# A change to a kernel

A Trainium2 kernel in raw Bass. Each change is traced through the code before it is run; then its result is given, and at the end why.

## The inputs

The reference program's inputs, by name, type and shape:

~~~text
dense_ctx: float32 [1024, 16]
ids: int32 [1024, 32]
tbl_0: float32 [125000, 32]
tbl_1: float32 [125000, 32]
tbl_2: float32 [125000, 32]
tbl_3: float32 [1250, 32]
tbl_4: float32 [1000, 32]
tbl_5: float32 [1000, 32]
tbl_6: float32 [1250, 32]
tbl_7: float32 [12500, 32]
tbl_8: float32 [1250, 32]
tbl_9: float32 [125000, 32]
tbl_10: float32 [1000, 32]
tbl_11: float32 [125000, 32]
tbl_12: float32 [1000, 32]
tbl_13: float32 [12500, 32]
tbl_14: float32 [1250, 32]
tbl_15: float32 [12500, 32]
tbl_16: float32 [12500, 32]
tbl_17: float32 [1250, 32]
tbl_18: float32 [1250, 32]
tbl_19: float32 [125000, 32]
tbl_20: float32 [125000, 32]
tbl_21: float32 [12500, 32]
tbl_22: float32 [12500, 32]
tbl_23: float32 [1250, 32]
tbl_24: float32 [1000, 32]
tbl_25: float32 [1000, 32]
tbl_26: float32 [12500, 32]
tbl_27: float32 [1250, 32]
tbl_28: float32 [1250, 32]
tbl_29: float32 [1000, 32]
tbl_30: float32 [1000, 32]
tbl_31: float32 [1250, 32]
W_top1: float32 [272, 512]
b_top1: float32 [512]
W_top2: float32 [512, 256]
b_top2: float32 [256]
W_top3: float32 [256, 1]
L0_rec_filter_0: float32 [1, 1024, 128]
L0_rec_filter_1: float32 [1, 4096, 128]
~~~

## The kernel

This version passes the check below. Parts that the changes do not touch are left out, as marked.

~~~python
from contextlib import ExitStack
import concourse.bass as bass
from concourse import mybir
F32 = mybir.dt.float32
F32R = mybir.dt.float32r
BF16 = mybir.dt.bfloat16
I32 = mybir.dt.int32
U32 = mybir.dt.uint32
ALU = mybir.AluOpType
ACT = mybir.ActivationFunctionType
AX = mybir.AxisListType
P = 128
FIELDS = 32
DIM = 32
BATCH = 1024
N1 = 128
N2 = 128
COLS = 512
B_TILE = COLS // DIM
TILES = BATCH // B_TILE
BLOCKS = BATCH // P
T_BLOCK = TILES // BLOCKS
PARTS = 3
XROWS = PARTS * FIELDS
H_CHUNK = 8
M_CHUNK = P // H_CHUNK
FORMS = FIELDS // H_CHUNK
TURNS = N1 // M_CHUNK
MG = TURNS // 2
GROUPS = 2 * FORMS
GCOLS = MG * COLS
S_CHUNK = P // FIELDS
SHIFTS = FIELDS // 2 // S_CHUNK
HALF = FIELDS // 2
KINDS = "PFPPPPFV"
LEAD = {"P": 5, "V": 5, "F": 1}
FULL = [g for g in range(GROUPS) if KINDS[g] == "F"]
SPLIT = [g for g in range(GROUPS) if KINDS[g] != "F"]
ON_POOL = [g for g in range(GROUPS) if KINDS[g] == "P"]
ON_DVE = [g for g in range(GROUPS) if KINDS[g] == "V"]
Z_RING = 3
HI_RING = 4
LO_RING = 3
POOL_CUTS = 1
MAKES = [sorted(((s + LEAD[KINDS[g]]) // GROUPS, g) for g in range(GROUPS)
                if (s + LEAD[KINDS[g]]) % GROUPS == g) for s in range(GROUPS)]
L1_AT = (3, 7)
ORDER = [made for step in MAKES for made in step]
AHEAD_OF = {g: ahead for ahead, g in ORDER}
FIRST = [g for ahead, g in ORDER if ahead]
LAST = [g for ahead, g in ORDER if not ahead]
MADE = FIRST + LAST
PAIRS = [MADE[2 * f:2 * f + 2] for f in range(FORMS)]
FORM_OF = [MADE.index(g) // 2 for g in range(GROUPS)]
HALF_OF = [MADE.index(g) % 2 for g in range(GROUPS)]
FORMS_AT = {0: (0, 2), 1: (0, 3), 2: (1, 0), 6: (1, 1)}
SELECTORS = FORMS + 1 + SHIFTS + 1
# ... lines 58 to 61 left out
CTX = 16
def ring_slot(parity, g, size):
    return (len(SPLIT) * parity + SPLIT.index(g)) % size
def slot_before(parity, g, size):
    at = len(SPLIT) * parity + SPLIT.index(g)
    back = next(n for n in range(1, 2 * len(SPLIT) + 1) if (at - n) % (2 * len(SPLIT)) % size == at % size)
    r = SPLIT.index(g) - back
    return -(r // len(SPLIT)), SPLIT[r % len(SPLIT)]
LAST_IN = sorted((max(g for g in SPLIT if ring_slot((TILES - 1) % 2, g, Z_RING) == n), n) for n in range(Z_RING))
T1_SLOT, T2_SLOT, H_SLOT = (n for _, n in LAST_IN)
def build_dlrm(nc, ctx_t, ids, tables, w_top1, b_top1, w_top2, b_top2, w_top3, filt0, filt0_t, filt1, selectors, out):
    es = ExitStack()
    with es:
        def sb(name, shape, dt):
            return es.enter_context(nc.sbuf_tensor(name, shape, dt))
        def sem(name):
            return es.enter_context(nc.semaphore(name))
        idx_now = sb("idx_now", [P, FIELDS], I32)
        emb = sb("emb", [P, FIELDS, DIM], F32)
        emb_t = sb("emb_t", [P, DIM, 32], F32)
        parts = sb("parts", [P, PARTS, 2, DIM, B_TILE], BF16)
        xs = sb("xs", [XROWS, 2 * T_BLOCK * COLS], BF16)
        sel = sb("sel", [XROWS, SELECTORS, P], BF16)
        rep = sb("rep", [P, COLS], F32)
        z1 = sb("z1", [P, MG, COLS], F32)
        z1_half = sb("z1_half", [3 * 32, COLS], F32)
        half_hl = sb("half_hl", [3 * 32, COLS], F32R)
        w0_lhh = sb("w0_lhh", [3 * 32, N1], F32R)
        w0 = sb("w0", [P, SHIFTS + 1, N1], F32)
        w1_hi = sb("w1_hi", [P, len(SPLIT), MG, N2], F32R)
        w1_lo = sb("w1_lo", [P, len(SPLIT), MG, N2], F32R)
        w1_full = sb("w1_full", [P, len(FULL), MG, N2], F32)
        prev = sb("prev", [P, 2, TURNS, COLS], F32)
        z = sb("z", [P, Z_RING + 1, GCOLS], F32)
        z_hi = sb("z_hi", [P, HI_RING, GCOLS], F32R)
        z_lo = sb("z_lo", [P, LO_RING, GCOLS], F32R)
        cur2 = sb("cur2", [P, DIM, B_TILE], F32)
        sums = sb("sums", [P, 2, BATCH], F32)
        ids_sb = sums[:, 1, BATCH - BLOCKS * FIELDS:BATCH].bitcast(I32).rearrange("p (k f) -> p k f", k=BLOCKS)
        w1_in_ring = z[:].rearrange("p r c -> p (r c)")[:, 0:len(SPLIT) * MG * N2]
        bias1 = sb("bias1", [P, TOP1 // P], F32)
        bias2 = sb("bias2", [P, TOP2 // P], F32)
        w3 = sb("w3", [P, TOP2 // P], F32)
        w0_t = z[:, Z_RING, 0:(SHIFTS + 1) * N1].rearrange("p (s n) -> p s n", n=N1)
        t1_w = z[:, T1_SLOT, 0:2 * TOP1].rearrange("p (k n) -> p k n", k=2)
        t1_wc = z[0:CTX, T1_SLOT, 2 * TOP1:3 * TOP1]
        t2_w = z[:, T2_SLOT, 0:4 * TOP2].rearrange("p (k n) -> p k n", k=4)
        ctx_sb = z[0:CTX, T2_SLOT, 4 * TOP2:4 * TOP2 + BATCH]
        hidden = [z[:, H_SLOT, :], z[:, Z_RING, :]]
        emb_tiles = emb_t[:].rearrange("p d (s b) -> p s d b", s=2)
        y = emb_t[0:1, :, :].rearrange("p d b -> p (d b)")
        ps = es.enter_context(nc.psum_tensor("ps", [P, 8, COLS], F32))
        X_BANK, S_BANK, ACC1, ACC2 = 0, 2, 4, 6
        ids_in = sem("ids_in")
        w0_in = sem("w0_in")
# ... lines 117 to 122 left out
        emb_taken = sem("emb_taken")
        part_ready = sem("part_ready")
        rest_ready = sem("rest_ready")
        parts_ready = sem("parts_ready")
        xs_first = sem("xs_first")
        xs_ready = sem("xs_ready")
        sel_ready = sem("sel_ready")
        w0_ready = sem("w0_ready")
        w1_hi_ready = sem("w1_hi_ready")
        w1_lo_ready = sem("w1_lo_ready")
        s_ready = sem("s_ready")
        rep_ready = sem("rep_ready")
        z1_ready = sem("z1_ready")
        half_hi = sem("half_hi")
        half_lo = sem("half_lo")
        w0_hi = sem("w0_hi")
        w0_lo = sem("w0_lo")
        l1_done = sem("l1_done")
        relu1_done = sem("relu1_done")
        sum1_done = sem("sum1_done")
# ... lines 143 to 150 left out
        cur2_free = sem("cur2_free")
# ... lines 152 to 154 left out
        TURN_DMAS = (2 * (MG - 1), 2 * (TURNS - MG))
        XS_DMAS = 4 * PARTS
        def spread_to(k):
            return 16 * XS_DMAS * k + 16 * (XS_DMAS - PARTS)
        def groups_to(t, g):
            return GROUPS * t + (g + 1)
        def made_to(t, g):
            if isinstance(t, int) and t == 0 and AHEAD_OF[g]:
                return FIRST.index(g) + 1
            if isinstance(t, int) and t == TILES - 1 and not AHEAD_OF[g]:
                return len(FIRST) + GROUPS * t + LAST.index(g) + 1
            return GROUPS * (t - AHEAD_OF[g]) + (len(FIRST) + ORDER.index((AHEAD_OF[g], g)) + 1)
        def rank(kind, t, g):
            return len(kind) * t + (kind.index(g) + 1)
        def z_slot(parity, g):
            return Z_RING if g in FULL else ring_slot(parity, g, Z_RING)
        def form_to(t, f):
            return FORMS * t + (f + 1)
        def reused(t, g, size):
            return not (isinstance(t, int) and slot_before(t % 2, g, size)[0] > t)
        def makes(t, parity, s):
            return [(t + ahead, g, parity ^ ahead) for ahead, g in MAKES[s]
                    if not (ahead and isinstance(t, int) and t == TILES - 1)]
        def at_start(t):
            return isinstance(t, int) and t == 0
        def every_tile(eng, tile):
            tile(0, 0, True)
            with eng.Fori(0, (TILES - 4) // 2) as i:
                tile(2 * i + 1, 1, True)
                tile(2 * i + 2, 0, True)
            tile(TILES - 3, 1, True)
            tile(TILES - 2, 0, False)
            tile(TILES - 1, 1, False)
        def every_tile_by_block(eng, tile):
            tile(0, 0, True)
            with eng.Fori(0, BLOCKS - 1) as k:
                tile(T_BLOCK * k + 1, 1, True)
                for part in range(PARTS):
                    tile(T_BLOCK * k + 2 + part, part % 2, True, k + 1, part)
                with eng.Fori(0, 2) as i:
                    tile(T_BLOCK * k + 2 * i + 5, 1, True)
                    tile(T_BLOCK * k + 2 * i + 6, 0, True)
            with eng.Fori(0, 2) as i:
                tile(TILES - T_BLOCK + 2 * i + 1, 1, True)
                tile(TILES - T_BLOCK + 2 * i + 2, 0, True)
            tile(TILES - 3, 1, True)
            tile(TILES - 2, 0, False)
            tile(TILES - 1, 1, False)
        block = es.enter_context(nc.Block())
        @block.sync
        def _(sp):
            sp.dma_start(ids_sb, ids.rearrange("(k p) f -> p k f", p=P)).then_inc(ids_in, 16)
            sp.dma_start(z[0:XROWS, 2, 0:SELECTORS * P], selectors).then_inc(sel_in, 16)
            sp.dma_start(w0[:], filt0).then_inc(w0_in, 16)
            sp.dma_start(w0_t, filt0_t).then_inc(w0_in, 16)
            sp.dma_start(w1_in_ring, filt1[:, 0:len(SPLIT) * MG * N2]).then_inc(w1_in, 16)
            for n in range(len(FULL)):
                sp.dma_start(w1_full[:, n, :, :].rearrange("p m n -> p (m n)"),
                             filt1[:, (len(SPLIT) + n) * MG * N2:(len(SPLIT) + n + 1) * MG * N2]).then_inc(small_in, 16)
            with nc.allow_non_contiguous_dma(reason="a few hundred bias and weight elements"):
                sp.dma_start(bias1[:], b_top1.rearrange("(c p) -> p c", p=P)).then_inc(small_in, 16)
                sp.dma_start(bias2[:], b_top2.rearrange("(c p) -> p c", p=P)).then_inc(small_in, 16)
                sp.dma_start(w3[:], w_top3.rearrange("(c p) o -> p (c o)", p=P)).then_inc(small_in, 16)
            def value(x):
                return x if isinstance(x, int) else sp.snap(x)
            def spread_parts(k):
                ready = value(k + 1)
                places = [value((k % 2) * (T_BLOCK * COLS) + q * 2 * COLS) for q in range(4)]
                sp.wait_ge(parts_ready, ready)
                for q, at in enumerate(places):
                    for part in range(PARTS):
                        sp.dma_start(xs[part * FIELDS:(part + 1) * FIELDS, bass.ds(at, 2 * COLS)],
                                     parts[q * 32:(q + 1) * 32, part, :, :, :].rearrange("p s d b -> p (s d b)")
                                     ).then_inc(xs_first if isinstance(k, int) and q == 0 else xs_ready, 16)
            def turn_prev(t, parity):
                ready = value(t + 1)
                sp.wait_ge(relu1_done, ready)
                for turn in range(1, TURNS):
                    cut = P - turn * M_CHUNK
                    done = turned[parity][turn // MG]
                    sp.dma_start(prev[0:cut, parity, turn, :],
                                 prev[turn * M_CHUNK:P, parity, 0, :]).then_inc(done, 16)
                    sp.dma_start(prev[cut:P, parity, turn, :],
                                 prev[0:turn * M_CHUNK, parity, 0, :]).then_inc(done, 16)
            spread_parts(0)
            turn_prev(0, 0)
            turn_prev(1, 1)
            def tile(t, parity, more, block=None, part=None):
                if not at_start(t) and not (isinstance(t, int) and t == TILES - 1):
                    turn_prev(t + 1, 1 - parity)
                if part == PARTS - 1:
                    spread_parts(block)
            every_tile_by_block(sp, tile)
            for g, _ in LAST_IN[:2]:
                if g in ON_POOL:
                    sp.wait_ge(lo_pool, rank(ON_POOL, TILES - 1, g))
                else:
                    sp.wait_ge(lo_dve, rank(ON_DVE, TILES - 1, g))
            sp.dma_start(t1_w, w_top1[0:2 * P, :].rearrange("(k p) n -> p k n", p=P)).then_inc(tower_in, 16)
            sp.dma_start(t1_wc, w_top1[2 * P:2 * P + CTX, :]).then_inc(tower_in, 16)
            sp.dma_start(ctx_sb, ctx_t).then_inc(tower_in, 16)
            sp.dma_start(t2_w, w_top2.rearrange("(k p) n -> p k n", p=P)).then_inc(tower_in, 16)
            sp.wait_ge(t_act, 14)
            sp.dma_start(out.rearrange("b o -> o b"), y).then_inc(y_out, 16)
            sp.wait_ge(y_out, 16)
        @block.gpsimd
        def _(pool):
            def gather(k, fields, idx):
                for f in fields:
                    nc.gpsimd.indirect_dma_start(
                        emb[:, f, :], None, tables[f],
                        bass.IndirectOffsetOnAxis(idx[:, f:f + 1].bitcast(U32), 0)).then_inc(gathered, 16)
            pool.wait_ge(ids_in, 16)
            gather(0, range(FIELDS), ids_sb[:, 0, :])
# ... lines 269 to 272 left out
            def low_part(t, g, parity):
                if g not in ON_POOL:
                    return
                pool.wait_ge(hi_ready, rank(SPLIT, t, g))
                back, used = slot_before(parity, g, LO_RING)
                if reused(t, g, LO_RING):
                    pool.wait_ge(mm_done, groups_to(t - back, used))
                for n in range(POOL_CUTS):
                    c = slice(n * GCOLS // POOL_CUTS, (n + 1) * GCOLS // POOL_CUTS)
                    last = nc.gpsimd.tensor_tensor(z_lo[:, ring_slot(parity, g, LO_RING), c],
                                                   z[:, z_slot(parity, g), c],
                                                   z_hi[:, ring_slot(parity, g, HI_RING), c].bitcast(F32),
                                                   ALU.subtract)
                last.then_inc(lo_pool, 1)
            for g in FIRST:
                low_part(0, g, 0)
            def tile(t, parity, k=None, fields=()):
                left = list(fields)
                for s in range(GROUPS):
                    for made in makes(t, parity, s):
                        low_part(*made)
                        if left and made[1] in ON_POOL:
                            gather(k, [left.pop(0)], idx_now)
                if left:
                    gather(k, left, idx_now)
            shares = [5, 5, 5, 5, 5, 4, 3, 0]
            by_tile = [range(sum(shares[:n]), sum(shares[:n + 1])) for n in range(T_BLOCK)]
            def half_before(k):
                for n in range(2):
                    tile(T_BLOCK * k + n + 1, (n + 1) % 2, k + 1, by_tile[6 + n])
            def half_after(k, more):
                if more:
                    pool.wait_ge(gathered, 16 * FIELDS * (k + 2))
                    nc.gpsimd.tensor_copy(idx_now[:], ids_sb[:, bass.ds(k + 2, 1), :].rearrange(
                        "p o f -> p (o f)")).then_inc(idx_ready, 1)
                    pool.wait_ge(idx_ready, k + 2)
                    pool.wait_ge(emb_taken, k + 2)
                for n in range(6):
                    tile(T_BLOCK * k + n + 3, (n + 1) % 2, k + 2, by_tile[n] if more else ())
# ... lines 312 to 322 left out
        def _(act):
            act.wait_ge(sel_in, 16)
            nc.scalar.activation(sel[:].rearrange("p k n -> p (k n)"), z[0:XROWS, 2, 0:SELECTORS * P],
                                 ACT.Copy).then_inc(sel_ready, 1)
            act.wait_ge(w0_ready, 1)
            nc.scalar.activation(w0_lhh[:], w0[0:96, SHIFTS, :], ACT.Copy).then_inc(w0_hi, 1)
            act.wait_ge(w1_in, 16)
            nc.scalar.activation(w1_hi[:].rearrange("p g m n -> p (g m n)"), w1_in_ring,
                                 ACT.Copy).then_inc(w1_hi_ready, 1)
            act.wait_ge(w1_hi_ready, 1)
            act.sem_inc(acc2_free, 2)
            def take_rep(t, first=False):
                act.wait_ge(s_ready, 4 * t + 1)
                if not first:
                    act.wait_ge(z1_ready, 3 * t)
                nc.scalar.activation(rep[:], ps[:, S_BANK, :], ACT.Copy).then_inc(rep_ready, 1)
            def relu1(t, parity, first=False):
                act.wait_ge(l1_done, t + 1)
                if not first:
                    act.wait_ge(z_ready, made_to(t - 2, LAST[-1]))
                    for half in range(2):
                        act.wait_ge(turned[parity][half], 16 * TURN_DMAS[half] * (t // 2))
                    act.wait_ge(sum1_done, t - 1)
                nc.scalar.activation(prev[:, parity, 0, :], ps[:, ACC1 + parity, :], ACT.Relu).then_inc(relu1_done, 1)
            def relu2(t, parity):
                act.wait_ge(mm_done, GROUPS * (t + 1))
                act.wait_ge(cur2_free, t + 1)
                nc.scalar.activation(cur2[:].rearrange("p d b -> p (d b)"), ps[:, ACC2 + parity, :],
                                     ACT.Relu).then_inc(acc2_free, 1)
            def high_part(t, g, parity):
                if g not in SPLIT:
                    return
                act.wait_ge(z_ready, made_to(t, g))
                back, used = slot_before(parity, g, HI_RING)
                if reused(t, g, HI_RING):
                    act.wait_ge(mm_done, groups_to(t - back, used))
                nc.scalar.activation(z_hi[:, ring_slot(parity, g, HI_RING), :], z[:, z_slot(parity, g), :],
                                     ACT.Copy).then_inc(hi_ready, 1)
            def high_half(t, first=False):
                act.wait_ge(z1_ready, 3 * t + 3)
                if not first:
                    act.wait_ge(l1_done, t)
                nc.scalar.activation(half_hl[:], z1_half[:], ACT.Copy).then_inc(half_hi, 1)
            def cast_part(k, part):
                if part == 0:
                    act.wait_ge(emb_taken, k + 1)
                    if not isinstance(k, int):
                        act.wait_ge(xs_ready, spread_to(k - 1))
                else:
                    act.wait_ge(rest_ready, 2 * k + part)
                nc.scalar.activation(parts[:, part, :, :, :], emb_tiles, ACT.Copy).then_inc(
                    parts_ready if part == PARTS - 1 else part_ready, 1)
            for part in range(PARTS):
                cast_part(0, part)
            for t in range(2):
                take_rep(t, t == 0)
                if t == 1:
                    high_part(0, FIRST[0], 0)
                high_half(t, t == 0)
                relu1(t, t, True)
            for g in FIRST[1:]:
                high_part(0, g, 0)
            def tile(t, parity, more, block=None, part=None):
                for s in range(GROUPS):
                    if block is not None and s == 3:
                        cast_part(block, part)
                    if s == 0 and not at_start(t) and not (isinstance(t, int) and t == TILES - 1):
                        relu1(t + 1, 1 - parity)
                    if more and s == 0:
                        take_rep(t + 2)
                    if s == 1 and not at_start(t):
                        relu2(t - 1, 1 - parity)
                    for made in makes(t, parity, s):
                        high_part(*made)
                    if more and s == 4:
                        high_half(t + 2)
            every_tile_by_block(act, tile)
            relu2(TILES - 1, 1)
            act.wait_ge(small_in, 16 * (3 + len(FULL)))
            act.wait_ge(mm_done, GROUPS * TILES)
            for half in range(2):
                for o in range(4):
                    act.wait_ge(t_mm, 4 * half + o + 1)
                    nc.scalar.activation(hidden[half][:, o * COLS:(o + 1) * COLS], ps[:, 4 * half + o, :],
                                         ACT.Relu, bias=bias1[:, o:o + 1]).then_inc(t_act, 1)
            for half in range(2):
                for o in range(2):
                    act.wait_ge(t_mm, 8 + 2 * half + o + 1)
                    nc.scalar.activation(z1[:, 2 * half + o, :], ps[:, 2 * half + o, :],
                                         ACT.Relu, bias=bias2[:, o:o + 1]).then_inc(t_act, 1)
            for half in range(2):
                act.wait_ge(t_mm, 12 + half + 1)
                nc.scalar.activation(y[0:1, half * COLS:(half + 1) * COLS], ps[0:1, 4 + half, :],
                                     ACT.Copy).then_inc(t_act, 1)
        @block.vector
        def _(dve):
            def take_emb(k):
                dve.wait_ge(gathered, 16 * FIELDS * (k + 1))
                if not isinstance(k, int):
                    dve.wait_ge(parts_ready, k)
                nc.vector.transpose(emb_t[:], emb[:].rearrange("p h d -> p d h")).then_inc(emb_taken, 1)
            def take_rest(k, part):
                dve.wait_ge(part_ready, 2 * k + part + 1)
                nc.vector.tensor_tensor(emb_tiles, emb_tiles, parts[:, part, :, :, :],
                                        ALU.subtract).then_inc(rest_ready, 1)
            def z1_part(t, n, first=False):
                dve.wait_ge(s_ready, 4 * t + 2 + n)
                if n == 0:
                    dve.wait_ge(rep_ready, t + 1)
                    if not first:
                        dve.wait_ge(l1_done, t)
                if n < 2:
                    nc.vector.tensor_tensor(z1[:, 2 * n:2 * n + 2, :], ps[:, S_BANK:S_BANK + 2, :],
                                            rep[:, None, :].to_broadcast([P, 2, COLS]), ALU.mult).then_inc(z1_ready, 1)
                else:
                    nc.vector.tensor_tensor(z1_half[:], ps[0:96, S_BANK, :], rep[0:96, :],
                                            ALU.mult).then_inc(z1_ready, 1)
            def sum1(t, parity):
                dve.wait_ge(relu1_done, t + 1)
                nc.vector.tensor_reduce(sums[:, 0, bass.ds(B_TILE * t, B_TILE)],
                                        prev[:, parity, 0, :].rearrange("p (d b) -> p b d", d=DIM),
                                        AX.X, ALU.add).then_inc(sum1_done, 1)
            def sum2(t):
                dve.wait_ge(acc2_free, t + 3)
                nc.vector.tensor_reduce(sums[:, 1, bass.ds(B_TILE * t, B_TILE)],
                                        cur2[:].rearrange("p d b -> p b d"), AX.X, ALU.add).then_inc(cur2_free, 1)
            def product(t, g, parity):
                half = HALF_OF[g]
                dve.wait_ge(x_ready, form_to(t, FORM_OF[g]))
                if g in FIRST[:2]:
                    dve.wait_ge(turned[parity][half], 16 * TURN_DMAS[half] * (t // 2 + 1))
                if g in FULL:
                    n = FULL.index(g) - 1
                    if n >= 0 or not at_start(t):
                        dve.wait_ge(mm_done, groups_to(t, FULL[n]) if n >= 0 else groups_to(t - 1, FULL[n]))
                elif reused(t, g, Z_RING):
                    back, used = slot_before(parity, g, Z_RING)
                    if used in ON_POOL:
                        dve.wait_ge(lo_pool, rank(ON_POOL, t - back, used))
                    else:
                        dve.wait_ge(lo_dve, rank(ON_DVE, t - back, used))
                nc.vector.tensor_tensor(z[:, z_slot(parity, g), :].rearrange("p (m c) -> p m c", m=MG),
                                        ps[:, X_BANK + FORM_OF[g] % 2, None, :].to_broadcast([P, MG, COLS]),
                                        prev[:, parity, half * MG:(half + 1) * MG, :], ALU.mult).then_inc(z_ready, 1)
            def low_part(t, g, parity):
                if g not in ON_DVE:
                    return
                dve.wait_ge(hi_ready, rank(SPLIT, t, g))
                back, used = slot_before(parity, g, LO_RING)
                if reused(t, g, LO_RING):
                    dve.wait_ge(mm_done, groups_to(t - back, used))
                nc.vector.tensor_tensor(z_lo[:, ring_slot(parity, g, LO_RING), :], z[:, z_slot(parity, g), :],
                                        z_hi[:, ring_slot(parity, g, HI_RING), :].bitcast(F32),
                                        ALU.subtract).then_inc(lo_dve, 1)
            def low_half(t):
                dve.wait_ge(half_hi, t + 1)
                nc.vector.tensor_tensor(half_hl[64:96, :], z1_half[64:96, :], half_hl[64:96, :].bitcast(F32),
                                        ALU.subtract).then_inc(half_lo, 1)
            nc.vector.memset(cur2[:], 0.0).then_inc(cur2_free, 1)
            dve.wait_ge(w0_in, 32)
            nc.vector.tensor_tensor(w0[:], w0[:], w0_t, ALU.add).then_inc(w0_ready, 1)
            dve.wait_ge(w0_hi, 1)
            nc.vector.tensor_tensor(w0_lhh[0:32, :], w0[0:32, SHIFTS, :], w0_lhh[0:32, :].bitcast(F32),
                                    ALU.subtract).then_inc(w0_lo, 1)
            dve.wait_ge(w1_hi_ready, 1)
            nc.vector.tensor_tensor(w1_lo[:].rearrange("p g m n -> p (g m n)"), w1_in_ring,
                                    w1_hi[:].rearrange("p g m n -> p (g m n)").bitcast(F32),
                                    ALU.subtract).then_inc(w1_lo_ready, 1)
            dve.wait_ge(w1_lo_ready, 1)
            dve.wait_ge(sel_ready, 1)
            take_emb(0)
            take_rest(0, 0)
            take_rest(0, 1)
            for t in range(2):
                for n in range(3):
                    if t == 1 and n == 2:
                        product(0, FIRST[0], 0)
                    z1_part(t, n, t == 0)
                low_half(t)
                if t == 0:
                    sum1(0, 0)
            def lows(pending, made):
                for one in pending:
                    low_part(*one)
                return [one for one in made if one[1] in ON_DVE]
            assert all(g in ON_POOL for g in FIRST)
            for g in FIRST[1:]:
                product(0, g, 0)
            def tile(t, parity, more, block=None, part=None):
                pending = []
                for s in range(GROUPS):
                    if block is not None and s == 2:
                        take_emb(block) if part == 0 else take_rest(block, part - 1)
                    if more and 1 <= s <= 3:
                        z1_part(t + 2, s - 1)
                    if s == 2 and not (isinstance(t, int) and t == TILES - 1):
                        sum1(t + 1, 1 - parity)
                    if s == 4 and not at_start(t):
                        sum2(t - 1)
                    made = makes(t, parity, s)
                    for one in made:
                        product(*one)
                    if made:
                        pending = lows(pending, made)
                    if more and s == 6:
                        low_half(t + 2)
                lows(pending, [])
# ... lines 530 to 532 left out
        def _(pe):
            def columns(t):
                return xs[:, bass.ds((t % (2 * T_BLOCK)) * COLS, COLS)]
            def spread(bank, form, t):
                return nc.tensor.matmul(ps[:, bank, :], sel[:, form, :], columns(t), start=True, stop=True)
            def l1_piece(t, n, first=False):
                if n == 0:
                    if isinstance(t, int) and t < 2:
                        pe.wait_ge(xs_first, 16 * PARTS)
                    else:
                        pe.wait_ge(xs_ready, spread_to(t // T_BLOCK))
                    if not first:
                        pe.wait_ge(z1_ready, 3 * t)
                    spread(S_BANK, FORMS, t).then_inc(s_ready, 1)
                elif n == 1:
                    pe.wait_ge(rep_ready, t + 1)
                    spread(S_BANK, FORMS + 1, t)
                    spread(S_BANK + 1, FORMS + 2, t).then_inc(s_ready, 1)
                elif n == 2:
                    pe.wait_ge(z1_ready, 3 * t + 1)
                    spread(S_BANK, FORMS + 3, t)
                    spread(S_BANK + 1, FORMS + 4, t).then_inc(s_ready, 1)
                else:
                    pe.wait_ge(z1_ready, 3 * t + 2)
                    spread(S_BANK, FORMS + 5, t).then_inc(s_ready, 1)
            def l1_matmuls(t, parity, n, first=False):
                if n == 0:
                    pe.wait_ge(z1_ready, 3 * t + 2)
                    if not first:
                        pe.wait_ge(relu1_done, t - 1)
                acc = ps[:, ACC1 + parity, :]
                for s in (2 * n, 2 * n + 1):
                    nc.tensor.matmul(acc, w0[:, s, :], z1[:, s, :], start=(s == 0), stop=False)
                if n == 1:
                    pe.wait_ge(half_lo, t + 1)
                    nc.tensor.matmul(acc, w0_lhh[:], half_hl[:], start=False, stop=True).then_inc(l1_done, 1)
            def x_form(t, f):
                if f >= 2:
                    pe.wait_ge(z_ready, made_to(t, PAIRS[f - 2][1]))
                elif not at_start(t):
                    pe.wait_ge(z_ready, made_to(t - 1, PAIRS[f + 2][1]))
                spread(X_BANK + f % 2, f, t).then_inc(x_ready, 1)
            def group(t, g, parity):
                acc = ps[:, ACC2 + parity, :]
                if g in FULL:
                    pe.wait_ge(z_ready, made_to(t, g))
                    for m in range(MG):
                        last = nc.tensor.matmul(acc, w1_full[:, FULL.index(g), m, :],
                                                z[:, Z_RING, m * COLS:(m + 1) * COLS],
                                                start=(g == 0 and m == 0), stop=(g == GROUPS - 1 and m == MG - 1))
                else:
                    hi = z_hi[:, ring_slot(parity, g, HI_RING), :]
                    lo = z_lo[:, ring_slot(parity, g, LO_RING), :]
                    pe.wait_ge(hi_ready, rank(SPLIT, t, g))
                    for m in range(MG):
                        c = slice(m * COLS, (m + 1) * COLS)
                        nc.tensor.matmul(acc, w1_lo[:, SPLIT.index(g), m, :], hi[:, c], start=(g == 0 and m == 0), stop=False)
                        nc.tensor.matmul(acc, w1_hi[:, SPLIT.index(g), m, :], hi[:, c], start=False, stop=False)
                    if g in ON_POOL:
                        pe.wait_ge(lo_pool, rank(ON_POOL, t, g))
                    else:
                        pe.wait_ge(lo_dve, rank(ON_DVE, t, g))
                    for m in range(MG):
                        c = slice(m * COLS, (m + 1) * COLS)
                        last = nc.tensor.matmul(acc, w1_hi[:, SPLIT.index(g), m, :], lo[:, c], start=False,
                                                stop=(g == GROUPS - 1 and m == MG - 1))
                last.then_inc(mm_done, 1)
            pe.wait_ge(sel_ready, 1)
            pe.wait_ge(w0_ready, 1)
            pe.wait_ge(w0_lo, 1)
            for t in range(2):
                for n in range(4):
                    l1_piece(t, n, t == 0)
# ... lines 606 to 609 left out
                l1_matmuls(t, t, 1, True)
            pe.wait_ge(w1_lo_ready, 1)
            pe.wait_ge(small_in, 16 * (3 + len(FULL)))
            def tile(t, parity, more):
                pe.wait_ge(acc2_free, t + 1)
                for g in range(GROUPS):
                    if more and g < 4:
                        l1_piece(t + 2, g)
                    if g in FORMS_AT:
                        ahead, f = FORMS_AT[g]
                        if not (ahead and isinstance(t, int) and t == TILES - 1):
                            x_form(t + ahead, f)
                    group(t, g, parity)
                    if more and g in L1_AT:
                        l1_matmuls(t + 2, parity, L1_AT.index(g))
            every_tile(pe, tile)
            pe.wait_ge(tower_in, 64)
            pe.wait_ge(z_ready, GROUPS * TILES)
            for half in range(2):
                c = slice(half * COLS, (half + 1) * COLS)
                pe.wait_ge(cur2_free, TILES - 31 if half == 0 else TILES + 1)
                for o in range(4):
                    n = slice(o * P, (o + 1) * P)
                    acc = ps[:, 4 * half + o, :]
                    nc.tensor.matmul(acc, t1_wc[:, n], ctx_sb[:, c], start=True, stop=False)
                    nc.tensor.matmul(acc, t1_w[:, 0, n], sums[:, 0, c], start=False, stop=False)
                    nc.tensor.matmul(acc, t1_w[:, 1, n], sums[:, 1, c], start=False, stop=True).then_inc(t_mm, 1)
            for half in range(2):
                pe.wait_ge(t_act, 4 * (half + 1))
                for o in range(2):
                    for k in range(4):
# ... lines 641 to 643 left out
            for half in range(2):
                pe.wait_ge(t_act, 8 + 2 * (half + 1))
                for k in range(2):
                    last = nc.tensor.matmul(ps[0:1, 4 + half, :], w3[:, k:k + 1], z1[:, 2 * half + k, :],
                                            start=(k == 0), stop=(k == 1))
                last.then_inc(t_mm, 1)
def selector_matrix():
    import numpy as np
    sel = np.zeros((PARTS, FIELDS, SELECTORS, P), np.float32)
    for row in range(P):
        j, low = row // 32, row % 32
        for f in range(FORMS):
            sel[:, H_CHUNK * f + row // M_CHUNK, f, row] = 1.0
        sel[:, low, FORMS, row] = 1.0
        for s in range(SHIFTS):
            sel[:, (low + S_CHUNK * s + j) % FIELDS, FORMS + 1 + s, row] = 1.0
        sel[:, (low + HALF) % FIELDS, FORMS + 1 + SHIFTS, row] = 1.0
    return sel.reshape(XROWS, SELECTORS * P)
def kernel(**inputs):
# ... lines 663 to 668 left out
    filt0 = np.zeros((P, SHIFTS + 1, N1), np.float32)
    filt0_t = np.zeros((P, SHIFTS + 1, N1), np.float32)
# ... lines 671 to 693 left out
    d = {n: nc.dram_tensor(n, x.shape, mybir.dt.from_np(x.dtype), kind="ExternalInput").ap() for n, x in arrays.items()}
    out = nc.dram_tensor("y_dram", (BATCH, 1), F32, kind="ExternalOutput").ap()
# ... lines 696 to 700 left out
~~~

## The check

Each version is built for the chip and then run in the instruction-level simulator with its race detector on. The run must end, and the outputs must be finite and agree with the reference within bounds. A version can fail by a data race, a semaphore race, a deadlock, NaN or inf, wrong values, a read of memory that it has not written, or a refusal by the build. The simulator fills memory that was never written with NaN and refuses most reads of bytes that still belong to an earlier tile.

## Change 1, to the kernel above

~~~diff
--- before.py
+++ after.py
@@ -32,6 +32,7 @@
 S_CHUNK = P // FIELDS
 SHIFTS = FIELDS // 2 // S_CHUNK
 HALF = FIELDS // 2
+Z1_SPLIT = 1
 KINDS = "PFPPPPFV"
 LEAD = {"P": 5, "V": 5, "F": 1}
 FULL = [g for g in range(GROUPS) if KINDS[g] == "F"]
@@ -67,6 +68,8 @@
     back = next(n for n in range(1, 2 * len(SPLIT) + 1) if (at - n) % (2 * len(SPLIT)) % size == at % size)
     r = SPLIT.index(g) - back
     return -(r // len(SPLIT)), SPLIT[r % len(SPLIT)]
+HIGH_FIRST_AT = 1
+LOW_FIRST_AT = 2
 LAST_IN = sorted((max(g for g in SPLIT if ring_slot((TILES - 1) % 2, g, Z_RING) == n), n) for n in range(Z_RING))
 T1_SLOT, T2_SLOT, H_SLOT = (n for _, n in LAST_IN)
 def build_dlrm(nc, ctx_t, ids, tables, w_top1, b_top1, w_top2, b_top2, w_top3, filt0, filt0_t, filt1, selectors, out):
@@ -79,15 +82,18 @@
         idx_now = sb("idx_now", [P, FIELDS], I32)
         emb = sb("emb", [P, FIELDS, DIM], F32)
         emb_t = sb("emb_t", [P, DIM, 32], F32)
-        parts = sb("parts", [P, PARTS, 2, DIM, B_TILE], BF16)
+        part_now = sb("part_now", [P, 2, DIM, B_TILE], BF16)
         xs = sb("xs", [XROWS, 2 * T_BLOCK * COLS], BF16)
         sel = sb("sel", [XROWS, SELECTORS, P], BF16)
         rep = sb("rep", [P, COLS], F32)
         z1 = sb("z1", [P, MG, COLS], F32)
-        z1_half = sb("z1_half", [3 * 32, COLS], F32)
         half_hl = sb("half_hl", [3 * 32, COLS], F32R)
         w0_lhh = sb("w0_lhh", [3 * 32, N1], F32R)
-        w0 = sb("w0", [P, SHIFTS + 1, N1], F32)
+        w0 = sb("w0", [P, SHIFTS - Z1_SPLIT, N1], F32)
+        w0_hi = sb("w0_hi", [P, Z1_SPLIT, N1], F32R)
+        w0_lo = sb("w0_lo", [P, Z1_SPLIT, N1], F32R)
+        z1_hi = sb("z1_hi", [P, Z1_SPLIT, COLS], F32R)
+        z1_lo = sb("z1_lo", [P, Z1_SPLIT, COLS], F32R)
         w1_hi = sb("w1_hi", [P, len(SPLIT), MG, N2], F32R)
         w1_lo = sb("w1_lo", [P, len(SPLIT), MG, N2], F32R)
         w1_full = sb("w1_full", [P, len(FULL), MG, N2], F32)
@@ -96,13 +102,16 @@
         z_hi = sb("z_hi", [P, HI_RING, GCOLS], F32R)
         z_lo = sb("z_lo", [P, LO_RING, GCOLS], F32R)
         cur2 = sb("cur2", [P, DIM, B_TILE], F32)
+        z1_half = cur2[0:3 * 32, :, :].rearrange("p d b -> p (d b)")
         sums = sb("sums", [P, 2, BATCH], F32)
         ids_sb = sums[:, 1, BATCH - BLOCKS * FIELDS:BATCH].bitcast(I32).rearrange("p (k f) -> p k f", k=BLOCKS)
         w1_in_ring = z[:].rearrange("p r c -> p (r c)")[:, 0:len(SPLIT) * MG * N2]
         bias1 = sb("bias1", [P, TOP1 // P], F32)
         bias2 = sb("bias2", [P, TOP2 // P], F32)
         w3 = sb("w3", [P, TOP2 // P], F32)
-        w0_t = z[:, Z_RING, 0:(SHIFTS + 1) * N1].rearrange("p (s n) -> p s n", n=N1)
+        w0_in_ring = z[:, Z_RING, 0:2 * (SHIFTS + 1) * N1].rearrange("p (h s n) -> p h s n", h=2, n=N1)
+        first_parts = z[:, Z_RING, 0:PARTS * COLS].bitcast(BF16).rearrange(
+            "p (r s d b) -> p r s d b", r=PARTS, s=2, d=DIM)
         t1_w = z[:, T1_SLOT, 0:2 * TOP1].rearrange("p (k n) -> p k n", k=2)
         t1_wc = z[0:CTX, T1_SLOT, 2 * TOP1:3 * TOP1]
         t2_w = z[:, T2_SLOT, 0:4 * TOP2].rearrange("p (k n) -> p k n", k=4)
@@ -123,7 +132,6 @@
         emb_taken = sem("emb_taken")
         part_ready = sem("part_ready")
         rest_ready = sem("rest_ready")
-        parts_ready = sem("parts_ready")
         xs_first = sem("xs_first")
         xs_ready = sem("xs_ready")
         sel_ready = sem("sel_ready")
@@ -135,8 +143,10 @@
         z1_ready = sem("z1_ready")
         half_hi = sem("half_hi")
         half_lo = sem("half_lo")
-        w0_hi = sem("w0_hi")
-        w0_lo = sem("w0_lo")
+        z1_hi_ready = sem("z1_hi_ready")
+        z1_lo_ready = sem("z1_lo_ready")
+        w0_hi_ready = sem("w0_hi_ready")
+        w0_lo_ready = sem("w0_lo_ready")
         l1_done = sem("l1_done")
         relu1_done = sem("relu1_done")
         sum1_done = sem("sum1_done")
@@ -156,6 +166,8 @@
         XS_DMAS = 4 * PARTS
         def spread_to(k):
             return 16 * XS_DMAS * k + 16 * (XS_DMAS - PARTS)
+        def part_to(k, part):
+            return PARTS * k + (part + 1)
         def groups_to(t, g):
             return GROUPS * t + (g + 1)
         def made_to(t, g):
@@ -205,8 +217,8 @@
         def _(sp):
             sp.dma_start(ids_sb, ids.rearrange("(k p) f -> p k f", p=P)).then_inc(ids_in, 16)
             sp.dma_start(z[0:XROWS, 2, 0:SELECTORS * P], selectors).then_inc(sel_in, 16)
-            sp.dma_start(w0[:], filt0).then_inc(w0_in, 16)
-            sp.dma_start(w0_t, filt0_t).then_inc(w0_in, 16)
+            sp.dma_start(w0_in_ring[:, 0, :, :], filt0).then_inc(w0_in, 16)
+            sp.dma_start(w0_in_ring[:, 1, :, :], filt0_t).then_inc(w0_in, 16)
             sp.dma_start(w1_in_ring, filt1[:, 0:len(SPLIT) * MG * N2]).then_inc(w1_in, 16)
             for n in range(len(FULL)):
                 sp.dma_start(w1_full[:, n, :, :].rearrange("p m n -> p (m n)"),
@@ -217,15 +229,22 @@
                 sp.dma_start(w3[:], w_top3.rearrange("(c p) o -> p (c o)", p=P)).then_inc(small_in, 16)
             def value(x):
                 return x if isinstance(x, int) else sp.snap(x)
-            def spread_parts(k):
-                ready = value(k + 1)
+            def spread_first():
+                for q in range(4):
+                    for part in range(PARTS):
+                        if q == 0:
+                            sp.wait_ge(part_ready, part_to(0, part))
+                        sp.dma_start(xs[part * FIELDS:(part + 1) * FIELDS, q * 2 * COLS:(q + 1) * 2 * COLS],
+                                     first_parts[q * 32:(q + 1) * 32, part, :, :, :].rearrange(
+                                         "p s d b -> p (s d b)")).then_inc(xs_first if q == 0 else xs_ready, 16)
+            def spread_part(k, part):
+                ready = value(part_to(k, part))
                 places = [value((k % 2) * (T_BLOCK * COLS) + q * 2 * COLS) for q in range(4)]
-                sp.wait_ge(parts_ready, ready)
+                sp.wait_ge(part_ready, ready)
                 for q, at in enumerate(places):
-                    for part in range(PARTS):
-                        sp.dma_start(xs[part * FIELDS:(part + 1) * FIELDS, bass.ds(at, 2 * COLS)],
-                                     parts[q * 32:(q + 1) * 32, part, :, :, :].rearrange("p s d b -> p (s d b)")
-                                     ).then_inc(xs_first if isinstance(k, int) and q == 0 else xs_ready, 16)
+                    sp.dma_start(xs[part * FIELDS:(part + 1) * FIELDS, bass.ds(at, 2 * COLS)],
+                                 part_now[q * 32:(q + 1) * 32, :, :, :].rearrange("p s d b -> p (s d b)")
+                                 ).then_inc(xs_ready, 16)
             def turn_prev(t, parity):
                 ready = value(t + 1)
                 sp.wait_ge(relu1_done, ready)
@@ -236,14 +255,14 @@
                                  prev[turn * M_CHUNK:P, parity, 0, :]).then_inc(done, 16)
                     sp.dma_start(prev[cut:P, parity, turn, :],
                                  prev[0:turn * M_CHUNK, parity, 0, :]).then_inc(done, 16)
-            spread_parts(0)
+            spread_first()
             turn_prev(0, 0)
             turn_prev(1, 1)
             def tile(t, parity, more, block=None, part=None):
                 if not at_start(t) and not (isinstance(t, int) and t == TILES - 1):
                     turn_prev(t + 1, 1 - parity)
-                if part == PARTS - 1:
-                    spread_parts(block)
+                if block is not None:
+                    spread_part(block, part)
             every_tile_by_block(sp, tile)
             for g, _ in LAST_IN[:2]:
                 if g in ON_POOL:
@@ -325,7 +344,8 @@
             nc.scalar.activation(sel[:].rearrange("p k n -> p (k n)"), z[0:XROWS, 2, 0:SELECTORS * P],
                                  ACT.Copy).then_inc(sel_ready, 1)
             act.wait_ge(w0_ready, 1)
-            nc.scalar.activation(w0_lhh[:], w0[0:96, SHIFTS, :], ACT.Copy).then_inc(w0_hi, 1)
+            nc.scalar.activation(w0_lhh[:], w0_in_ring[0:96, 0, SHIFTS, :], ACT.Copy).then_inc(w0_hi_ready, 1)
+            nc.scalar.activation(w0_hi[:], w0_in_ring[:, 0, 0:Z1_SPLIT, :], ACT.Copy).then_inc(w0_hi_ready, 1)
             act.wait_ge(w1_in, 16)
             nc.scalar.activation(w1_hi[:].rearrange("p g m n -> p (g m n)"), w1_in_ring,
                                  ACT.Copy).then_inc(w1_hi_ready, 1)
@@ -347,6 +367,8 @@
             def relu2(t, parity):
                 act.wait_ge(mm_done, GROUPS * (t + 1))
                 act.wait_ge(cur2_free, t + 1)
+                if not (isinstance(t, int) and t >= TILES - 2):
+                    act.wait_ge(half_lo, t + 3)
                 nc.scalar.activation(cur2[:].rearrange("p d b -> p (d b)"), ps[:, ACC2 + parity, :],
                                      ACT.Relu).then_inc(acc2_free, 1)
             def high_part(t, g, parity):
@@ -362,20 +384,26 @@
                 act.wait_ge(z1_ready, 3 * t + 3)
                 if not first:
                     act.wait_ge(l1_done, t)
-                nc.scalar.activation(half_hl[:], z1_half[:], ACT.Copy).then_inc(half_hi, 1)
+                nc.scalar.activation(half_hl[:], z1_half, ACT.Copy).then_inc(half_hi, 1)
+            def high_first(t):
+                act.wait_ge(z1_ready, 3 * t + 1)
+                nc.scalar.activation(z1_hi[:], z1[:, 0:Z1_SPLIT, :], ACT.Copy).then_inc(z1_hi_ready, 1)
             def cast_part(k, part):
                 if part == 0:
                     act.wait_ge(emb_taken, k + 1)
-                    if not isinstance(k, int):
-                        act.wait_ge(xs_ready, spread_to(k - 1))
                 else:
                     act.wait_ge(rest_ready, 2 * k + part)
-                nc.scalar.activation(parts[:, part, :, :, :], emb_tiles, ACT.Copy).then_inc(
-                    parts_ready if part == PARTS - 1 else part_ready, 1)
+                if isinstance(k, int):
+                    place = first_parts[:, part, :, :, :]
+                else:
+                    act.wait_ge(xs_ready, spread_to(k - 1) + 64 * part)
+                    place = part_now[:]
+                nc.scalar.activation(place, emb_tiles, ACT.Copy).then_inc(part_ready, 1)
             for part in range(PARTS):
                 cast_part(0, part)
             for t in range(2):
                 take_rep(t, t == 0)
+                high_first(t)
                 if t == 1:
                     high_part(0, FIRST[0], 0)
                 high_half(t, t == 0)
@@ -394,6 +422,8 @@
                         relu2(t - 1, 1 - parity)
                     for made in makes(t, parity, s):
                         high_part(*made)
+                    if more and s == HIGH_FIRST_AT:
+                        high_first(t + 2)
                     if more and s == 4:
                         high_half(t + 2)
             every_tile_by_block(act, tile)
@@ -419,11 +449,12 @@
             def take_emb(k):
                 dve.wait_ge(gathered, 16 * FIELDS * (k + 1))
                 if not isinstance(k, int):
-                    dve.wait_ge(parts_ready, k)
+                    dve.wait_ge(part_ready, part_to(k - 1, PARTS - 1))
                 nc.vector.transpose(emb_t[:], emb[:].rearrange("p h d -> p d h")).then_inc(emb_taken, 1)
             def take_rest(k, part):
-                dve.wait_ge(part_ready, 2 * k + part + 1)
-                nc.vector.tensor_tensor(emb_tiles, emb_tiles, parts[:, part, :, :, :],
+                dve.wait_ge(part_ready, part_to(k, part))
+                place = first_parts[:, part, :, :, :] if isinstance(k, int) else part_now[:]
+                nc.vector.tensor_tensor(emb_tiles, emb_tiles, place,
                                         ALU.subtract).then_inc(rest_ready, 1)
             def z1_part(t, n, first=False):
                 dve.wait_ge(s_ready, 4 * t + 2 + n)
@@ -435,7 +466,7 @@
                     nc.vector.tensor_tensor(z1[:, 2 * n:2 * n + 2, :], ps[:, S_BANK:S_BANK + 2, :],
                                             rep[:, None, :].to_broadcast([P, 2, COLS]), ALU.mult).then_inc(z1_ready, 1)
                 else:
-                    nc.vector.tensor_tensor(z1_half[:], ps[0:96, S_BANK, :], rep[0:96, :],
+                    nc.vector.tensor_tensor(z1_half, ps[0:96, S_BANK, :], rep[0:96, :],
                                             ALU.mult).then_inc(z1_ready, 1)
             def sum1(t, parity):
                 dve.wait_ge(relu1_done, t + 1)
@@ -474,16 +505,26 @@
                 nc.vector.tensor_tensor(z_lo[:, ring_slot(parity, g, LO_RING), :], z[:, z_slot(parity, g), :],
                                         z_hi[:, ring_slot(parity, g, HI_RING), :].bitcast(F32),
                                         ALU.subtract).then_inc(lo_dve, 1)
+            def low_first(t):
+                dve.wait_ge(z1_hi_ready, t + 1)
+                nc.vector.tensor_tensor(z1_lo[:], z1[:, 0:Z1_SPLIT, :],
+                                        z1_hi[:].bitcast(F32), ALU.subtract).then_inc(z1_lo_ready, 1)
             def low_half(t):
                 dve.wait_ge(half_hi, t + 1)
                 nc.vector.tensor_tensor(half_hl[64:96, :], z1_half[64:96, :], half_hl[64:96, :].bitcast(F32),
                                         ALU.subtract).then_inc(half_lo, 1)
             nc.vector.memset(cur2[:], 0.0).then_inc(cur2_free, 1)
             dve.wait_ge(w0_in, 32)
-            nc.vector.tensor_tensor(w0[:], w0[:], w0_t, ALU.add).then_inc(w0_ready, 1)
-            dve.wait_ge(w0_hi, 1)
-            nc.vector.tensor_tensor(w0_lhh[0:32, :], w0[0:32, SHIFTS, :], w0_lhh[0:32, :].bitcast(F32),
-                                    ALU.subtract).then_inc(w0_lo, 1)
+            w0_sum = w0_in_ring[:, 0, :, :]
+            nc.vector.tensor_tensor(w0_sum, w0_sum, w0_in_ring[:, 1, :, :], ALU.add).then_inc(w0_ready, 1)
+            dve.wait_ge(w0_ready, 1)
+            nc.vector.tensor_copy(w0[:], w0_sum[:, Z1_SPLIT:SHIFTS, :]).then_inc(w0_lo_ready, 1)
+            dve.wait_ge(w0_hi_ready, 2)
+            nc.vector.tensor_tensor(w0_lhh[0:32, :], w0_sum[0:32, SHIFTS, :], w0_lhh[0:32, :].bitcast(F32),
+                                    ALU.subtract).then_inc(w0_lo_ready, 1)
+            nc.vector.tensor_tensor(w0_lo[:], w0_sum[:, 0:Z1_SPLIT, :], w0_hi[:].bitcast(F32),
+                                    ALU.subtract).then_inc(w0_lo_ready, 1)
+            dve.wait_ge(w0_lo_ready, 3)
             dve.wait_ge(w1_hi_ready, 1)
             nc.vector.tensor_tensor(w1_lo[:].rearrange("p g m n -> p (g m n)"), w1_in_ring,
                                     w1_hi[:].rearrange("p g m n -> p (g m n)").bitcast(F32),
@@ -498,6 +539,8 @@
                     if t == 1 and n == 2:
                         product(0, FIRST[0], 0)
                     z1_part(t, n, t == 0)
+                    if n == 1:
+                        low_first(t)
                 low_half(t)
                 if t == 0:
                     sum1(0, 0)
@@ -506,6 +549,7 @@
                     low_part(*one)
                 return [one for one in made if one[1] in ON_DVE]
             assert all(g in ON_POOL for g in FIRST)
+            dve.wait_ge(xs_ready, spread_to(0))
             for g in FIRST[1:]:
                 product(0, g, 0)
             def tile(t, parity, more, block=None, part=None):
@@ -513,12 +557,14 @@
                 for s in range(GROUPS):
                     if block is not None and s == 2:
                         take_emb(block) if part == 0 else take_rest(block, part - 1)
+                    if s == 3 and not at_start(t):
+                        sum2(t - 1)
                     if more and 1 <= s <= 3:
                         z1_part(t + 2, s - 1)
+                    if more and s == LOW_FIRST_AT:
+                        low_first(t + 2)
                     if s == 2 and not (isinstance(t, int) and t == TILES - 1):
                         sum1(t + 1, 1 - parity)
-                    if s == 4 and not at_start(t):
-                        sum2(t - 1)
                     made = makes(t, parity, s)
                     for one in made:
                         product(*one)
@@ -561,8 +607,14 @@
                     if not first:
                         pe.wait_ge(relu1_done, t - 1)
                 acc = ps[:, ACC1 + parity, :]
-                for s in (2 * n, 2 * n + 1):
-                    nc.tensor.matmul(acc, w0[:, s, :], z1[:, s, :], start=(s == 0), stop=False)
+                for s in range(max(2 * n, Z1_SPLIT), 2 * n + 2):
+                    nc.tensor.matmul(acc, w0[:, s - Z1_SPLIT, :], z1[:, s, :], start=(s == Z1_SPLIT), stop=False)
+                if n == 0:
+                    pe.wait_ge(z1_lo_ready, t + 1)
+                    for s in range(Z1_SPLIT):
+                        nc.tensor.matmul(acc, w0_lo[:, s, :], z1_hi[:, s, :], start=False, stop=False)
+                        nc.tensor.matmul(acc, w0_hi[:, s, :], z1_hi[:, s, :], start=False, stop=False)
+                        nc.tensor.matmul(acc, w0_hi[:, s, :], z1_lo[:, s, :], start=False, stop=False)
                 if n == 1:
                     pe.wait_ge(half_lo, t + 1)
                     nc.tensor.matmul(acc, w0_lhh[:], half_hl[:], start=False, stop=True).then_inc(l1_done, 1)
@@ -598,8 +650,7 @@
                                                 stop=(g == GROUPS - 1 and m == MG - 1))
                 last.then_inc(mm_done, 1)
             pe.wait_ge(sel_ready, 1)
-            pe.wait_ge(w0_ready, 1)
-            pe.wait_ge(w0_lo, 1)
+            pe.wait_ge(w0_lo_ready, 3)
             for t in range(2):
                 for n in range(4):
                     l1_piece(t, n, t == 0)
~~~

### Trace

1. Hunks in order.
- Constants: `Z1_SPLIT=1`, `HIGH_FIRST_AT=1`, `LOW_FIRST_AT=2`.
- Buffers: `parts` becomes `part_now`. `w0` shrinks to 3 blocks. `w0_hi`, `w0_lo`, `z1_hi`, `z1_lo` are new. `z1_half` becomes a view of `cur2[0:96]`.
- Views of `z[:, 3]`: `w0_in_ring`, `first_parts`.
- Semaphores: `parts_ready` goes; `part_ready` counts 3 per block; `z1_hi_ready`, `z1_lo_ready`, `w0_hi_ready`, `w0_lo_ready` are new.
- SP: `spread_first`, `spread_part` per part.
- ACT: `w0_hi` copy, a `half_lo` wait in `relu2`, `high_first`, new `cast_part`.
- DVE: `low_first`, new w0 setup, an `xs_ready` wait, `sum2` moved from s=4 to s=3.
- PE: block 0 of layer 1 as three F32R matmuls; startup waits.

2. Shapes and space. SHIFTS=4, so `w0_in_ring` takes 2·5·128=1280 of 2048 columns. `first_parts` takes 1536 fp32 columns = 3072 bf16 = 3·2·32·16, which matches. Removed bytes per partition: 6144+2048+2560=10752; added: 2048+1536+1024+4096=8704. Space falls. The copy into `w0` takes blocks 1:4, three blocks. F32R operands go to matmul as `w0_lhh` does.

3. Schedule. MAKES works out as s0: g1,g5; s2: g7; s3: next g0; s5: g6, next g2; s6: next g3; s7: next g4. FIRST=[0,2,3,4], LAST=[1,5,7,6].

4. Startup in ring slot 3. DVE waits `w0_in` 32, adds in place, and waits `w0_ready` 1 before the `w0` copy. ACT makes `w0_lhh` and `w0_hi` (`w0_hi_ready`=2), and DVE waits for 2 before both subtractions. `w0_lo_ready` reaches 3. PE waits for 3, covering the dropped `w0_ready` wait. Can `cast_part(0,0)` overwrite w0 columns 0:512 while DVE reads them? It waits `emb_taken` 1, and `take_emb(0)` follows `dve.wait_ge(w0_lo_ready, 3)`. All reads have finished.

5. Leaving `first_parts`. The first product into slot 3 is (0,1), in tile 0 at s=0. DVE waits `xs_ready` 144 = 9 DMAs, q=1..3. The three q=0 DMAs raise `xs_first`, which DVE never waits on. Are they ordered? PE waits `xs_first` 48 before `l1_piece(0,0)`, whose `s_ready` leads to DVE's `z1_part(0,0)`. All twelve reads precede the product. The Trainium skill's DMA page says only the full count proves landing; 144 and 48 are the full totals issued then, since the next xs DMA needs `part_ready` 4, from tile 2.

6. Block loads. For k=1: `cast_part(1,0)` at tile 2 waits `xs_ready` 144; SP waits `part_ready` 4 and issues 4 DMAs (+64). `take_rest(1,0)` at tile 3 s=2 waits `part_ready` 4. `cast_part(1,1)` waits `rest_ready` 3 and `xs_ready` 208, so both readers of `part_now` are finished. Part 2 waits 272; afterwards the total is 336=`spread_to(1)`. Each intermediate threshold equals everything issued so far, so no later DMA can fill it. `take_emb(k)` waits `part_to(k-1,2)`=3k, the last cast reading `emb_t`. The last block k=7 has the same counts.

7. Is the earlier write into `xs` safe? Block 2 part 0 now goes at tile 10 over block 0. ACT has by then passed `relu2(9)`, which waits `mm_done` 80, so PE issued and completed the x_forms of tile 7. The chain ACT, `part_ready`, SP orders the DMA.

8. `z1_half` in `cur2`, the likeliest collision. The memset precedes `z1_part(0,2)` on DVE with waits on later DVE completions between. In tile t≥1:
- ACT s=1 `relu2(t-1)` writes `cur2`.
- DVE s=3 `sum2(t-1)` waits `acc2_free` t+2 and reads it, then `z1_part(t+2,2)` writes rows 0:96. The VectorE queue is strict FIFO, and read precedes write.
- ACT s=4 copies, DVE s=6 `low_half(t+2)` makes `half_lo` t+3.
- `relu2(t)` in tile t+1 waits `half_lo` t+3, plus `cur2_free` t+1 from `sum2(t-1)`.

Thus all readers finish first. Tile 0 has no sum2; `z1_part(2,0)` waits `l1_done` 2, hence `low_half(1)` has ended. At the end `relu2(61)` waits 64=TILES, which `low_half(63)` gives in tile 61; 62 and 63 skip the wait and nothing writes `z1_half` after 63.

9. `z1_hi`/`z1_lo` reuse. `high_first(t)` waits `z1_ready` 3t+1, from `z1_part(t,0)`, which waited `l1_done` t. All layer-1 matmuls of t-1, and the `low_first(t-1)` they waited for, are done. `low_first(t)` waits `z1_hi_ready` t+1, itself behind the z1 write, so the same-engine RAW has its semaphore. `z1_lo` is overwritten only after the same `l1_done`.

10. PSUM. `l1_matmuls` n=0 runs s=1 with start, then adds three matmuls with start False to the same bank, full 128 partitions and 512 columns; n=1 runs s=2,3 and the half with stop. The zero-region clear comes first, so nothing is lost. Terms lo·hi, hi·hi, hi·lo keep near-fp32 accuracy.

11. Deadlock, middle tile t. ACT s=0 `high_part(t,5)` needs `mm_done` of (t,0), which is PE g=0 work made in tile t-1. ACT s=1 `relu2(t-1)` needs `mm_done` 8t and `half_lo` t+2, made by DVE in t-1 at s=6. `high_first(t+2)` needs DVE s=1, which needs PE piece 1 at g=1; PE needs `rep_ready` from ACT s=0. DVE s=2 needs piece 2 at g=2, behind group(t,1), made at s=0. `low_first` needs ACT s=1. DVE s=3 `sum2(t-1)` needs ACT s=1 only. PE at g=3 waits `z1_lo_ready` t+3 from DVE s=2. No arrow turns back.

12. Prologue. For t=1 ACT runs `high_first(1)` before `high_part(0,0)`; DVE runs `z1_part(1,0)`, `z1_part(1,1)`, `low_first(1)`, then the product. PE's left-out lines 606 to 609 stand around l1 n=0; that call needs `z1_lo_ready` 2, given before the product, so an x_form on either side of it can be reached.

13. Names. The old semaphores `w0_hi`, `w0_lo` were renamed at every printed use; `parts_ready` has no printed use left. SP takes more snaps, each short-lived.

14. Weighing: no printed access is left unordered, and no count is off. The riskiest new access is `relu2` writing `cur2` over `z1_half`, closed by `act.wait_ge(half_lo, t + 3)`; next is slot 3's first product, closed by `dve.wait_ge(xs_ready, spread_to(0))` with PE's `xs_first`. The forecast is a pass, with residual doubt over the bitcast and the unseen lines.

Verdict before the run: it passes the check (chance of passing: 86 in 100).

### Result

The version failed with a data race.

~~~text
RaceCondition: Single-core race (core 0)
WRITE(cur2) without proper synchronization with prior op READ(cur2) which is DVE instruction #47, but this WRITE is only synchronized with DVE instructions through #43.
Prior Instruction I-2347 : DVE TensorReduce out=[dt.float32@sums_set:R[DVE_tmp_2354][[2048, 128], [1, 16]]] in=[dt.float32@cur2_set:[[512, 128], [1, 16], [16, 32]]] op=AluOpType.add axis=AxisListType.X  update:S[cur2_free]++1
Current Instruction I-2359 : DVE TensorTensor wait:S[s_ready]>=R[DVE_tmp_2356] out=[dt.float32@cur2_set:[[512, 96], [1, 512]]] in=[dt.float32@ps_set+1024:[[4096, 96], [1, 512]], dt.float32@rep_set:[[512, 96], [1, 512]]] op=AluOpType.mult  update:S[z1_ready]++1
~~~

## Trying a fix

The message puts `sum2`'s TensorReduce (I-2347, DVE #47), reading `cur2`, before the 96-row TensorTensor I-2359 of `z1_part(t + 2, 2)`, writing `cur2`. The write is ordered only behind DVE #43. Change 1 set this off by making `z1_half` a view of `cur2`; both instructions run at s=3. Between them stands only the wait on `s_ready`, which a PE matmul raises without waiting for `sum2`. Queue order, on which step 8 relied, does not prove that the read has completed. `sum2(t - 1)` raises `cur2_free` to t+1: one from the memset, then t sums. A repair can wait for that count between the two. In the tile body it spares the prologue, where no `sum2` runs. The other printed DVE reuses of `cur2`, `z1` and `z1_lo` have completion waits.

~~~diff
--- before.py
+++ after.py
@@ -560,4 +560,6 @@
                     if s == 3 and not at_start(t):
                         sum2(t - 1)
+                    if more and s == 3:
+                        dve.wait_ge(cur2_free, t + 1)
                     if more and 1 <= s <= 3:
                         z1_part(t + 2, s - 1)
~~~

The wait cannot pass before `sum2(t - 1)` has completed, so the write over `cur2` follows the read. In tile 0 the memset already gives 1. `sum2(t - 1)` stands earlier in the same queue, so the wait adds no cycle between engines, and `cur2_free` gets no new increment. No space is added. A fault in later tiles or at a left-out line could still be hidden, but the printed reuse chains close, so a pass is likely. Chance of passing: 88 in 100.

The patched version passed the check.

The run confirms that a wait on `cur2_free` between `sum2` and the 96-row write ends the reported race, and that no second fault shows in this check; the patched version was not run on a chip. The patch cures the fault. It gives up only issuing that write before `sum2` completes, and keeps every part of the change. The wait could equally stand directly after the `sum2(t - 1)` call, under `more`.

## Why change 1 failed

The deciding rule comes from the message: order on the vector engine's queue does not count as synchronization, even for a write after a read. The passing kernel had a separate `z1_half`. There the next writer of `cur2`, `relu2`, waited `cur2_free`.

Chip harm is not settled. The Trainium skill's VectorE page measures same-engine read-after-write hazards. Its sketch has the last input consumed before the next operation, but it adds that an instruction that is not held starts earlier.

The trace in hindsight. Step 8 went wrong, although it found the exact pair. It closed it with "The VectorE queue is strict FIFO, and read precedes write", taking issue order as completion order. The later sentence "Thus all readers finish first" therefore did not follow for `sum2`.

The printed code would have shown the gap. Tracing `s_ready` back from `z1_part` with n=2 reaches `z1_part(t, 1)`, issued before `sum2`. The increment `cur2_free` from `sum2` had only `relu2` as a per-tile waiter in the loop, and none on the vector engine.

The same step demanded a later completed instruction for the memset, and step 9 a semaphore for a same-engine read after write. Neither demand was made of this write after read. Step 14's "no printed access is left unordered" inherits the error. The byte totals of step 2, the `xs_ready` thresholds of step 6 and the schedule of step 3 recount correctly.

To carry over. When a buffer is turned into a view of another in raw Bass, list every reader and writer of the host buffer, those on the new writer's own engine included. For each that comes before a new write by a compute engine other than TensorE, find a semaphore wait or an explicit drain that proves it complete. The race detector did not accept the vector queue's order for a write after a read.
